# A change to a kernel

A Trainium2 kernel in raw Bass. Each change is traced through the code before it is run; then its result is given, and at the end why.

## The inputs

From the reference program:

~~~python
kernel_name = 'mk_seq_postln_d4_jaxref_r8_2ce64b'
~~~

The reference program's inputs, by name, type and shape:

~~~text
L0_attn_query: float32 [1, 2048, 128]
L0_attn_Wq: float32 [128, 128]
L0_attn_bq: float32 [128]
L0_attn_Wk: float32 [128, 128]
L0_attn_bk: float32 [128]
L0_attn_Wv: float32 [128, 128]
L0_attn_bv: float32 [128]
L0_attn_Wo: float32 [128, 128]
L0_attn_bo: float32 [128]
L0_ffn_router_w: float32 [8, 128]
L0_ffn_router_b: float32 [8]
L0_ffn_w1: float32 [8, 1024, 128]
L0_ffn_b1: float32 [8, 1024]
L0_ffn_w2: float32 [8, 128, 512]
L0_ffn_b2: float32 [8, 128]
L1_attn_Wq: float32 [128, 128]
L1_attn_bq: float32 [128]
L1_attn_Wk: float32 [128, 128]
L1_attn_bk: float32 [128]
L1_attn_Wv: float32 [128, 128]
L1_attn_bv: float32 [128]
L1_attn_Wo: float32 [128, 128]
L1_attn_bo: float32 [128]
L1_attn_decay_param: float32 []
L1_ffn_w1_w: float32 [512, 128]
L1_ffn_w1_s: float32 [512]
L1_ffn_w2_w: float32 [512, 128]
L1_ffn_w2_s: float32 [512]
L1_ffn_h1_w: float32 [512, 512]
L1_ffn_h1_s: float32 [512]
L1_ffn_h2_w: float32 [512, 512]
L1_ffn_h2_s: float32 [512]
L1_ffn_w3_w: float32 [128, 512]
L1_ffn_w3_s: float32 [128]
L2_attn_W_in: float32 [128, 256]
L2_attn_conv_x_w: float32 [4, 1, 128]
L2_attn_conv_x_b: float32 [128]
L2_attn_conv_z_w: float32 [4, 1, 128]
L2_attn_conv_z_b: float32 [128]
L2_attn_W_xdbl: float32 [128, 96]
L2_attn_W_dt: float32 [64, 128]
L2_attn_inv_dt: float32 [128]
L2_attn_D: float32 [128]
L2_attn_W_out: float32 [256, 128]
L2_attn_b_out: float32 [128]
L2_ffn_wqkv: float32 [2, 128, 1536]
L2_ffn_q_scale: float32 [2, 64]
L2_ffn_k_scale: float32 [2, 64]
L2_ffn_wo: float32 [2, 512, 128]
L2_ffn_ln_g: float32 [2, 128]
L2_ffn_ln_b: float32 [2, 128]
L2_ffn_w1: float32 [2, 128, 682]
L2_ffn_b1: float32 [2, 682]
L2_ffn_w2: float32 [2, 341, 128]
L2_ffn_b2: float32 [2, 128]
L3_attn_scaling: float32 [64]
L3_attn_qkv_w: float32 [1536, 128]
L3_attn_qkv_b: float32 [1536]
L3_attn_o_w: float32 [128, 1024]
L3_attn_o_b: float32 [128]
L3_ffn_w1_w: float32 [512, 128]
L3_ffn_w1_s: float32 [512]
L3_ffn_w2_w: float32 [512, 128]
L3_ffn_w2_s: float32 [512]
L3_ffn_h1_w: float32 [512, 512]
L3_ffn_h1_s: float32 [512]
L3_ffn_h2_w: float32 [512, 512]
L3_ffn_h2_s: float32 [512]
L3_ffn_w3_w: float32 [128, 512]
L3_ffn_w3_s: float32 [128]
~~~

## The kernel

This version passes the check below. Parts that the changes do not touch are left out, as marked.

~~~python
from contextlib import ExitStack
import numpy as np
import concourse.bass as bass
from concourse import mybir
F32 = mybir.dt.float32
BF16 = mybir.dt.bfloat16
F16 = mybir.dt.float16
I32 = mybir.dt.int32
U32 = mybir.dt.uint32
ALU = mybir.AluOpType
ACT = mybir.ActivationFunctionType
AX = mybir.AxisListType
T, P, NT, NB = 2048, 128, 16, 4
HID2 = 341
BLK3 = [(0, 128), (128, 128), (256, 85)]
SPEC = [
    ("ident", 128), ("bmask", 128), ("hmask", 16), ("sin", 16), ("cos", 16), ("ones", 128),
    ("b0", 384), ("bo0", 128), ("rb", 8), ("iota8", 8), ("mb1", 64), ("mb2", 128),
    ("l1bq", 1), ("l1bk", 1), ("l1bkv", 256), ("l1bo", 128), ("decay", 1), ("expn", 128), ("tri", 128),
    ("trow", 128), ("scol", 1),
    ("f1s1", 4), ("f1s2", 4), ("f1h1", 4), ("f1h2", 4), ("f1s3", 128),
    ("cxw", 4), ("czw", 4), ("cxb", 1), ("czb", 1), ("invdt", 1), ("Dp", 1), ("bout", 128), ("acol", 16),
# ... lines 23 to 26 left out
OFF, NC = {}, 0
# ... lines 28 to 30 left out
BSPEC = [("identb", 128), ("maskS", 192), ("selB", 2048), ("selC", 2048), ("selm", 1024)]
BOFF, NBC = {}, 0
# ... lines 33 to 36 left out
    def __init__(self, sem):
        self.sem, self.n, self.ops, self.seen = sem, 0, [], {}
    def wait(self, *after):
        for t in after:
            if t is None:
                continue
            if isinstance(t, list):
                self.wait(*t)
                continue
            sem, v = t
            if self.seen.get(id(sem), 0) < v:
                self.seen[id(sem)] = v
                self.ops.append(lambda e, s=sem, n=v: e.wait_ge(s, n))
    def run(self, fn, *after):
        self.wait(*after)
        self.ops.append(fn)
    def do(self, fn, *after):
        self.wait(*after)
        self.n += 1
        self.ops.append(lambda e: fn(e).then_inc(self.sem, 1))
        return (self.sem, self.n)
    @property
    def last(self):
        return (self.sem, self.n)
class Ring:
    def __init__(self, bufs):
        self.bufs, self.free, self.i = bufs, [[] for _ in bufs], 0
    def take(self):
        k = self.i % len(self.bufs)
        self.i += 1
        return k, self.bufs[k], self.free[k]
    def release(self, k, *tokens):
        self.free[k] = list(tokens)
def program(nc, A, out, upto=8):
    ctx = ExitStack()
    with ctx:
        def sb(name, shape, dt=F32):
            return ctx.enter_context(nc.sbuf_tensor(name, shape, dt))
        X = sb("X", [P, NT, P])
        XT = sb("XT", [P, T + 1])
        CB = sb("CB", [P, NC])
        CBB = sb("CBB", [P, NBC], BF16)
# ... lines 79 to 81 left out
        NWK = 21700
        WK = sb("WK", [P, NWK])
        WO2 = sb("WO2", [P, 256])
        XB = sb("XB", [P, 4, P])
        ST = sb("ST", [P, 4, 4, 6])
        MV = sb("MV", [P, 4, 4, 2])
        NR = sb("NR", [P, 3, 256])
        PS = ctx.enter_context(nc.psum_tensor("PS", [P, 8, 512], F32))
        eye = CB[:, OFF["ident"][0]:OFF["ident"][0] + 128]
        def c(name, a=0, b=None, p0=0, p1=P):
            o, w = OFF[name]
            return CB[p0:p1, o + a:o + (w if b is None else b)]
        def cb(name, a=0, b=None, p0=0, p1=P):
            o, w = BOFF[name]
            return CBB[p0:p1, o + a:o + (w if b is None else b)]
        def wk(off, n):
            assert off + n <= NWK, (off, n)
            return WK[:, off:off + n]
        def sem(name):
            return ctx.enter_context(nc.semaphore(name))
        pe, act, dve, pool, sp = (Eng(sem(f"s_{n}")) for n in ("pe", "act", "dve", "pool", "sp"))
        engines = [pe, act, dve, pool, sp]
        def mm(o, l, r, start, stop, *after, sig=False, skip=False):
            f = lambda e: e.matmul(o, l, r, start=start, stop=stop, skip_group_check=skip)
            return pe.do(f, *after) if sig else pe.run(f, *after)
        def tr(o, i, *after, sig=False):
            f = lambda e: e.transpose(o, i, eye)
            return pe.do(f, *after) if sig else pe.run(f, *after)
        def av(o, i, func, *after, bias=0.0, scale=1.0):
            return act.do(lambda e: e.activation(o, i, func, bias=bias, scale=scale), *after)
        def tt(eng, o, a, b, op, *after):
            return eng.do(lambda e: e.tensor_tensor(o, a, b, op), *after)
        def ts(eng, o, a, s1, s2, op0, op1, *after):
            if op1 is None:
                return eng.do(lambda e: e.tensor_scalar(o, a, s1, None, op0), *after)
            return eng.do(lambda e: e.tensor_scalar(o, a, s1, s2, op0, op1), *after)
        def stt(o, a, s, b, op0, op1, *after):
            return dve.do(lambda e: e.scalar_tensor_tensor(out=o, in0=a, scalar=s, in1=b, op0=op0, op1=op1), *after)
        def cp(eng, o, i, *after):
            return eng.do(lambda e: e.tensor_copy(o, i), *after)
        def red(o, i, op, *after, negate=None):
            return dve.do(lambda e: e.tensor_reduce(o, i, AX.X, op, negate=negate), *after)
        def ms(eng, o, v, *after):
            return eng.do(lambda e: e.memset(o, v), *after)
        def rcp(o, i, *after):
            return dve.do(lambda e: e.reciprocal(o, i), *after)
        def load(dst, src, *after):
            s = sem(f"s_ld{load.n}")
            load.n += 1
            sp.run(lambda e: e.dma_start(dst, src).then_inc(s, 16), *after)
            return (s, 16)
        load.n = 0
        def barrier():
            ends = [e.last for e in (pe, act, dve, pool) if e.n]
            for e in (pe, act, dve, pool):
                e.wait(ends)
            return ends
        def rsqrt(o, v, n, slot, *after):
            a, b = NR[:, 0, slot:slot + n], NR[:, 1, slot:slot + n]
            t = dve.do(lambda e: e.tensor_single_scalar(a.bitcast(I32), v.bitcast(I32), 1, ALU.logical_shift_right), *after)
            t = ts(dve, o.bitcast(I32), a.bitcast(I32), -1.0, 1597463007.0, ALU.mult, ALU.add, t)
            for _ in range(3):
                t = tt(dve, a, o, o, ALU.mult, t)
                t = stt(b, a, -0.5, v, ALU.mult, ALU.mult, t)
                t = stt(o, b, 1.5, o, ALU.add, ALU.mult, t)
            return t
        def bank(b, n=512, p0=0, p1=P):
            return PS[p0:p1, b, 0:n]
        x_keep = nc.dram_tensor("x_keep", (P, T), F32, kind="Internal").ap()
# ... lines 151 to 163 left out
        d_f1 = load(W1[:, :], A["f1w"])
        state = {"x": d_x, "free": []}
        def transpose_x(banks, shifted=False):
            ring = Ring(banks)
            done = []
            for b in range(NB):
                k, bk, free = ring.take()
                for j in range(4):
                    t = tr(PS[:, bk, j * 128:(j + 1) * 128], X[:, 4 * b + j, :], d_cb, state["x"], free, sig=(j == 3))
                if not shifted:
                    if b % 2:
                        u = av(XT[:, b * 512:(b + 1) * 512], bank(bk), ACT.Copy, t)
                    else:
                        u = cp(dve, XT[:, b * 512:(b + 1) * 512], bank(bk), t)
                    done.append(u)
                    ring.release(k, u)
                else:
                    u = cp(dve, XT[0:64, b * 512:(b + 1) * 512], bank(bk, p1=64), t)
                    v = av(XT[64:128, b * 512 + 1:(b + 1) * 512 + 1], bank(bk, p0=64), ACT.Copy, t)
                    done.append([u, v])
                    ring.release(k, u, v)
            return done
        def ln_stats(slot, y, tok):
            for j in range(4):
                s = dve.do(lambda e, j=j: e.bn_stats(ST[:, slot, j, :], y[:, j, :]), tok)
            for j in range(4):
                a = dve.do(lambda e, j=j: e.bn_aggr(MV[:, slot, j, :], ST[:, slot, j, :]), s)
            return a
        def ln_scale(slot, n, tok):
            var = NR[:, 2, slot * 4:slot * 4 + 4 * n]
            rs = NR[:, 2, 16 + slot * 4:16 + slot * 4 + 4 * n]
            s = ts(dve, var.rearrange("p (s j) -> p s j", j=4), MV[:, slot:slot + n, :, 1], 1e-5, None, ALU.add, None, tok)
            return rs, rsqrt(rs, var, 4 * n, slot * 4, s)
        def add_bias(row, *after):
            state["x"] = tt(pool, X[:, :, :], X[:, :, :], row.unsqueeze(1).broadcast_to([P, NT, P]), ALU.add, state["x"], pool.last, *after)
        def ln_block(b, src, src_tok, n):
            xs = X[:, 4 * b:4 * b + 4, :]
            t0 = tt(dve, xs, src, xs, ALU.add, src_tok, state["x"])
            a = ln_stats(b, xs, t0)
            if (b + 1) % n:
# ... lines 204 to 208 left out
            for i in range(4 * n):
# ... lines 210 to 212 left out
                else:
                    u = ts(dve, X[:, t, :], X[:, t, :], MV[:, t // 4, t % 4, 0:1], r, ALU.subtract, ALU.mult, s)
            state["normed"] = state.get("normed", []) + [u, v]
            if b == NB - 1:
                state["x"] = state.pop("normed")
            return t0
        def l0_attn():
            wqkv, wo = W2[:, 0:384], W2[:, 384:512]
            Q, K, V = wk(0, 2048).rearrange("p (t f) -> p t f", t=NT), wk(2048, 2048).rearrange("p (t f) -> p t f", t=NT), wk(4096, NT * 129).rearrange("p (t f) -> p t f", t=NT)
            o = 4096 + NT * 129
            TMP = [wk(o + i * 512, 512) for i in range(2)]
# ... lines 224 to 226 left out
            R = wk(o, 576).rearrange("p (s f) -> p s f", s=4)
            o += 576
            QT, CQT = wk(o, 2048), wk(o + 2048, 2048)
            o += 4096
            NUM = [wk(o + i * 288, 288) for i in range(3)]
            o += 864
            AO = wk(o, 2048).rearrange("p (t f) -> p t f", t=NT)
            o += 2048
            SM = [wk(o + i * 64, 64) for i in range(2)]
            o += 128
            AT = QT
# ... lines 238 to 246 left out
            def project(t):
                k, bk, free = ring.take()
                proj[t] = (k, bk, mm(bank(bk, 384), XT[:, t * 128:(t + 1) * 128], wqkv, True, True, d_w2, xt[t // 4], free, sig=True))
            def first(t):
                k, bk, m = proj.pop(t)
                kt, tb, tfree = tmp.take()
                qk = tb[:, 0:256]
                a = tt(dve, qk, PS[:, bk, 0:256], c("b0", 0, 256), ALU.add, m, tfree)
                v = tt(dve, V[:, t, 0:128], PS[:, bk, 256:384], c("b0", 256, 384), ALU.add, m)
                ring.release(k, v, a)
                g = qk.rearrange("p (g d) -> p g d", d=8)
                sm = SM[t % 2]
                a = red(sm[:, 0:32], g, ALU.max, a)
                a = tt(dve, g, g, sm[:, 0:32].unsqueeze(2).broadcast_to([P, 32, 8]), ALU.subtract, a)
                mid[t] = (kt, g, av(qk, qk, ACT.Exp, a), v)
# ... lines 262 to 297 left out
            for b in range(NB):
# ... lines 299 to 301 left out
                s_ = slice(b * 512, (b + 1) * 512)
                u = av(QT[:, s_], bank(bk), ACT.Copy, m)
                w = ts(dve, CQT[:, s_], QT[:, s_], -1.0, 1.0, ALU.mult, ALU.add, u)
                ring.release(k, u)
# ... lines 306 to 310 left out
            def numer(t):
# ... lines 312 to 318 left out
                N = [nb[:, 0:144], nb[:, 144:288]]
# ... lines 320 to 324 left out
            def quotient(t):
                kn, nb, pieces = num.pop(t)
                n2 = nb.rearrange("p (b f) -> p b f", b=2)
                den = n2[:, :, 128:144]
                a = ts(dve, den, den, 1e-6, None, ALU.max, None, pieces)
                a = rcp(den, den, a)
                nv = n2[:, :, 0:128].rearrange("p b (h d) -> p b h d", d=8)
                a = tt(dve, nv, nv, den.unsqueeze(3).broadcast_to([P, 2, 16, 8]), ALU.mult, a)
                a = tt(pool, AO[:, t, :], nb[:, 0:128], nb[:, 144:272], ALU.add, a)
                nr.release(kn, a)
                aod.append(a)
# ... lines 336 to 343 left out
            for b in range(NB):
                k, bk, free = ring.take()
                for j in range(4):
                    m = tr(PS[:, bk, j * 128:(j + 1) * 128], AO[:, 4 * b + j, :], aod[4 * b + j], qt, free, sig=(j == 3))
                u = av(AT[:, b * 512:(b + 1) * 512], bank(bk), ACT.Copy, m, last_q)
                ring.release(k, u)
                ev.append(u)
            ring = Ring([6, 7])
            for b in range(NB):
                k, bk, free = ring.take()
                for j in range(4):
                    t = 4 * b + j
                    m = mm(PS[:, bk, j * 128:(j + 1) * 128], AT[:, t * 128:(t + 1) * 128], wo, True, True, ev[b], rd, free, sig=(j == 3))
                ring.release(k, ln_block(b, PS[:, bk, :].rearrange("p (t f) -> p t f", t=4), m, 4))
        def l0_ffn():
            XH, XL = wk(0, 1024).bitcast(F16), wk(1024, 1024).bitcast(F16)
            WH = [wk(2048 + e * 1536, 768).bitcast(F16) for e in range(8)]
            WL = [wk(2816 + e * 1536, 768).bitcast(F16) for e in range(8)]
            G3 = wk(14336, 1024).bitcast(BF16)
            GS = [wk(15360 + i * 512, 512) for i in range(2)]
            S1 = [wk(16384 + i * 512, 512) for i in range(3)]
            HF = [wk(17920 + i * 512, 512) for i in range(3)]
            HP = [wk(19456 + i * 512, 512).bitcast(F16).rearrange("p (s n) -> p s n", s=2) for i in range(4)]
            o = [19456]
            def small(n, w=8):
                o[0] += n
                return wk(o[0] - n, n).rearrange("p (t e) -> p t e", e=w)
            G, L, M8, IX, IF, O1, RG = (small(128) for _ in range(7))
            GW = small(64, 16)
            GP = small(768, 48).bitcast(BF16)
            MB1, MB2 = wk(21504, 64), wk(21568, 128)
            GT = XT
# ... lines 376 to 378 left out
            for b in range(NB):
                s_ = slice(b * 512, (b + 1) * 512)
                k, bk, free = ring.take()
                for j in range(4):
                    t = tr(PS[:, bk, j * 128:(j + 1) * 128], X[:, 4 * b + j, :], state["x"], free, sig=(j == 3))
                u = av(XT[:, s_], bank(bk), ACT.Copy, t)
                v = av(XH[:, s_], bank(bk), ACT.Copy, t)
                w = tt(dve, XL[:, s_], bank(bk), XH[:, s_], ALU.subtract, v)
                ring.release(k, w)
                xt.append(u)
                xd.append(w)
            def split_parts(e, part):
                for src, o_, n in ((W0[:, e * 1024:(e + 1) * 1024], 0, 256), (W0[:, 8192 + e * 512:8192 + (e + 1) * 512], 1024, 128)):
                    yield src[:, part * n:(part + 1) * n], slice(o_ + part * n, o_ + (part + 1) * n)
            def split_high(e, part):
                for src, q_ in split_parts(e, part):
                    h = av(WH[e][:, q_], src, ACT.Copy, d_moe[e], scale=64.0)
                return h
            def split_low(e, part, h):
                for src, q_ in split_parts(e, part):
                    wd[e].append(stt(WL[e][:, q_], src, 64.0, WH[e][:, q_], ALU.mult, ALU.subtract, h))
# ... lines 400 to 433 left out
            def first(j):
                s_ = slice(j["b"] * 512, (j["b"] + 1) * 512)
                e, kb = j["e"], j["kb"]
                toks = []
                for r_, o_ in ((r1, kb * 128), (r2, 512 + kb * 128)):
                    k, bk, free = r_.take()
                    for i, (wt, x_) in enumerate(((WH, XH), (WL, XH), (WH, XL))):
                        m = mm(bank(bk), wt[e][:, o_:o_ + 128], x_[:, s_], i == 0, i == 2, wd[e], xd, free, sig=(i == 2))
                    toks.append((k, bk, m))
                j["gated"], j["up"] = toks
            def silu(j):
                e, kb = j["e"], j["kb"]
                k1, b1, m1 = j["gated"]
                ks, s1, sf = s1r.take()
                a = av(s1, bank(b1), ACT.Silu, m1, sf, bias=c("mb1", e * 8 + kb, e * 8 + kb + 1), scale=1.0 / 64)
                r1.release(k1, a)
                gs, gd = j["gate"]
                j["s1"] = (ks, s1, tt(pool, s1, s1, gs, ALU.mult, a, gd))
            def hidden(j):
                e, kb = j["e"], j["kb"]
                k2, b2, m2 = j["up"]
                ks, s1, a = j["s1"]
                kh, hf, ff = hfr.take()
                h = stt(hf, bank(b2), MB1[:, e * 8 + 4 + kb:e * 8 + 5 + kb], s1, ALU.add, ALU.mult, m2, a, ff, mb1)
                r2.release(k2, h)
                s1r.release(ks, h)
                kp, hb, pf = hpr.take()
                j["h"] = (kh, hf, kp, hb, av(hb[:, 0, :], hf, ACT.Copy, h, pf))
            def low(j):
                kh, hf, kp, hb, hh = j["h"]
                j["hl"] = tt(dve, hb[:, 1, :], hf, hb[:, 0, :], ALU.subtract, hh)
                hfr.release(kh, j["hl"])
            def second(j):
                e, kb = j["e"], j["kb"]
                _, _, kp, hb, _ = j["h"]
                for i, (wt, hx) in enumerate(((WH, 0), (WL, 0), (WH, 1))):
                    m = mm(j["acc"][1], wt[e][:, 1024 + kb * 128:1024 + (kb + 1) * 128], hb[:, hx, :], False, e == 7 and kb == 3 and i == 2, j["hl"], sig=(i == 2))
                hpr.release(kp, m)
                return m
# ... lines 473 to 477 left out
            for b_ in range(NB):
                s_ = slice(b_ * 512, (b_ + 1) * 512)
                k, bk, free = ring.take()
                for j in range(4):
                    m = tr(PS[0:8, bk, j * 128:(j + 1) * 128], G[:, 4 * b_ + j, :], g, free, sig=(j == 3))
                u = av(GT[0:8, s_], bank(bk, p1=8), ACT.Copy, m)
                ring.release(k, u)
                k, bk, free = ring.take()
                for j in range(4):
                    m = mm(PS[0:96, bk, j * 128:(j + 1) * 128], GP[:, 4 * b_ + j, :], cb("identb"), True, True, gp, d_cbb, free, sig=(j == 3))
                v = av(G3[0:96, s_], bank(bk, p1=96), ACT.Copy, m)
                ring.release(k, v)
                gt.append([u, v])
            for i in range(2):
                ar.release(i, gt)
            for i in range(128 + 3):
                if i < 128:
# ... lines 495 to 497 left out
                    if not kb:
# ... lines 499 to 502 left out
                        kgs, gs, gf = gsr.take()
                        gd = av(gs, bank(bg), ACT.Copy, m, gf)
                        gr.release(kg, gd)
                    if not kb and not e:
# ... lines 507 to 521 left out
                if i >= 3:
                    j = jobs[i - 3]
                    m = second(j)
                    if j["e"] == 7 and j["kb"] == 3:
                        ka_, acc = j["acc"]
                        a = av(XB[:, :, :].rearrange("p t f -> p (t f)"), acc, ACT.Copy, m, state.get("xb"), scale=1.0 / 512)
                        ar.release(ka_, a)
                        kx, bx, fx = gr.take()
                        for q in range(4):
                            m = tr(PS[:, bx, q * 128:(q + 1) * 128], XB[:, q, :], a, fx, sig=(q == 3))
                        state["xb"] = m
                        gr.release(kx, ln_block(j["b"], PS[:, bx, :].rearrange("p (t f) -> p t f", t=4), m, 4))
        def l1_attn():
            w = W2[:, 520:1032]
            QT, KT = wk(0, 2048), wk(2048, 2048)
            K, V = wk(4096, 2048).rearrange("p (t f) -> p t f", t=NT), wk(6144, 2048).rearrange("p (t f) -> p t f", t=NT)
            DT, QD = wk(8192, 128), wk(8320, 2048)
            DROW, SC = wk(10368, 128), wk(10496, 16)
            OT = wk(10896, 2048)
            TM = [wk(12944 + i * 512, 512) for i in range(4)]
# ... lines 542 to 581 left out
            MS = wk(14992, 2048).rearrange("p (t f) -> p t f", t=NT)
            PT = [wk(17040 + i * 512, 512) for i in range(2)]
# ... lines 584 to 602 left out
            def kv_product(p):
                kt, tb, x1, v = mid[p]
                x1 = stt(tb[:, 0:256], tb[:, 0:256], 0.0, tb[:, 256:512], ALU.max, ALU.add, x1)
                x1 = ts(dve, K[:, 2 * p:2 * p + 2, :], two(tb[:, 0:256]), SC[:, 6:7], None, ALU.mult, None, x1, d3)
                tr_.release(kt, x1)
                k, bk, free = ring3.take()
                for j in range(2):
                    t = 2 * p + j
                    m = mm(PS[:, bk, j * 128:(j + 1) * 128], K[:, t, :], V[:, t, :], True, True, x1, v, free, sig=(j == 1))
                mid[p] = (k, bk, m)
                kvd.append(v)
            def kv_state(p, md):
                k, bk, m = mid.pop(p)
                for j in range(2):
                    t = 2 * p + j
                    src = PS[:, bk, j * 128:(j + 1) * 128]
                    if t == 0:
                        md = cp(dve, MS[:, 1, :], src, m)
                    elif t < NT - 1:
                        md = stt(MS[:, t + 1, :], MS[:, t, :], SC[:, 7:8], src, ALU.mult, ALU.add, m, d4, md)
                ring3.release(k, md)
                return md
# ... lines 625 to 635 left out
            def scores(b):
                k, bk, free = rp.take()
                for j in range(4):
                    s_ = slice((4 * b + j) * 128, (4 * b + j + 1) * 128)
                    m = mm(PS[:, bk, j * 128:(j + 1) * 128], KT[:, s_], QT[:, s_], True, True, qd, kd, free, sig=(j == 3))
                kp, pb_, pf = ptr.take()
                a = tt(dve, four(pb_), four(bank(bk)), DT.unsqueeze(1).broadcast_to([P, 4, 128]), ALU.mult, m, d1, pf)
                rp.release(k, a)
                pd[b] = (kp, pb_, a)
            def outputs(b):
# ... lines 646 to 653 left out
                ptr.release(kp, m)
                o_ = av(OT[:, b * 512:(b + 1) * 512], bank(bk), ACT.Copy, m)
                ring.release(k, o_)
                od.append(o_)
# ... lines 658 to 668 left out
        def tern(W, loaded, f):
# ... lines 670 to 708 left out
            for b in range(NB):
# ... lines 710 to 714 left out
                p3 = PS[:, bk, :].rearrange("p (t f) -> p t f", t=4)
                a = tt(dve, XB[:, :, :], p3, c(f + "s3").unsqueeze(1).broadcast_to([P, 4, P]), ALU.mult, m, state.get("xb"))
                ring.release(k, a)
                state["xb"] = ln_block(b, XB[:, :, :], a, 4)
        def mamba():
            w_in, w_x, w_dt = W2[:, 1032:1288], W2[:, 1288:1384], W2[0:64, 1384:1512]
            PX, PZ = wk(0, 2051), wk(2051, 2051)
            o = 4102
            U, ZS = wk(o, 2048), wk(o + 2048, 2048)
            DE, DU = wk(0, 2048), W0[:, 6228:8276]
            LOW = wk(o + 4096, 2048)
            SPL = wk(o + 6144, 1024).bitcast(BF16)
            o += 7168
            RB = [wk(o + i * 2048, 2048) for i in range(5)]
            YA = RB[0]
            CS = [LOW[:, i * 512:(i + 1) * 512] for i in range(4)]
# ... lines 731 to 736 left out
            def project(h, b):
                dst = (PX, PZ)[h]
                k, bk, free = ring.take()
                m = mm(bank(bk), w_in[:, h * 128:(h + 1) * 128], XT[:, b * 512:(b + 1) * 512], True, True, d_w2, xt[b], free, sig=True)
                cd[h, b] = av(dst[:, 1 + b * 512:1 + (b + 1) * 512], bank(bk), ACT.Copy, m)
                ring.release(k, cd[h, b])
            def conv(src, wn, tmp, j, a, n, *after):
                if not j:
                    return ts(dve, tmp[:, a:a + n], src[:, a:a + n], c(wn, 0, 1), None, ALU.mult, None, *after)
                return stt(tmp[:, a:a + n], src[:, a + j:a + j + n], c(wn, j, j + 1), tmp[:, a:a + n], ALU.mult, ALU.add, *after)
            BC = [None] * NB
# ... lines 748 to 752 left out
            def hidden(b):
                s_ = slice(b * 512, (b + 1) * 512)
                a = [cd[0, b], cd[0, min(b + 1, 3)], cd[0, max(b - 1, 0)], z]
                for j in range(4):
                    a = conv(PX, "cxw", RB[4], j, b * 512, 512, a)
                ud[b] = [a, av(U[:, s_], RB[4][:, s_], ACT.Silu, a, bias=c("cxb"))]
            def parts(b):
                s_ = slice(b * 512, (b + 1) * 512)
                k, bk, free = ring.take()
                m = mm(PS[0:64, bk, :], w_x[:, 0:64], U[:, s_], True, True, ud[b], free, sig=True)
                l = av(LOW[0:64, s_], PS[0:64, bk, :], ACT.Copy, m)
                ring.release(k, l)
                k, bk, free = ring.take()
                m = mm(PS[0:32, bk, :], w_x[:, 64:96], U[:, s_], True, True, free, sig=True)
                p32, pm = RB[2][0:32, s_], RB[3][0:32, s_]
                a = av(SPL[0:32, s_], PS[0:32, bk, :], ACT.Copy, m)
                r = tt(dve, p32, PS[0:32, bk, :], SPL[0:32, s_], ALU.subtract, a)
                ring.release(k, r)
                a = av(SPL[32:64, s_], p32, ACT.Copy, r)
                low[b] = (l, av(pm, SPL[32:64, s_], ACT.Copy, a))
            def last_part(b):
                s_ = slice(b * 512, (b + 1) * 512)
                p32, pm = RB[2][0:32, s_], RB[3][0:32, s_]
                l, a = low[b]
                a = tt(dve, p32, p32, pm, ALU.subtract, a)
                BC[b] = [a, l, av(SPL[64:96, s_], p32, ACT.Copy, a)]
            def delta(b):
                s_ = slice(b * 512, (b + 1) * 512)
                k, bk, free = ring.take()
                m = mm(bank(bk), w_dt, LOW[0:64, s_], True, True, BC[b], free, sig=True)
                a = av(E1[:, s_], bank(bk), ACT.Abs, m, iv, bias=inv2)
                r = ts(dve, DE[:, s_], bank(bk), inv2, 0.0, ALU.add, ALU.max, a, [u[0] for u in ud])
                ring.release(k, a, r)
                dd[b] = [a, r]
# ... lines 787 to 801 left out
            for b in range(NB):
# ... lines 803 to 805 left out
                dl.append(tt(dve, DU[:, s_], DE[:, s_], U[:, s_], ALU.mult, a))
            ra, rh = Ring(RB[0:2]), Ring(RB[2:5])
            for r_ in (ra, rh):
                for i in range(len(r_.bufs)):
                    r_.release(i, dl)
# ... lines 811 to 815 left out
            def scale_in(n, b):
                d = st[n]
                if not b:
                    d["h"] = rh.take()
                    d["a"] = ra.take()
                    d["e"] = av(d["a"][1], DE, ACT.Exp, dl, d["a"][2], scale=-float(n + 1))
                s_ = slice(b * 512, (b + 1) * 512)
                k, bk, free = rB.take()
                m = mm(bank(bk), cb("selB", n * 128, (n + 1) * 128), SPL[:, s_], True, True, BC, zs, d_cbb, free, sig=True)
                d["w"] = tt(dve, d["h"][1][:, s_], DU[:, s_], bank(bk), ALU.mult, m, d["h"][2])
                rB.release(k, d["w"])
            def scan(n):
                d = st[n]
                hb, da = d["h"][1], d["a"][1]
                d["s"] = dve.do(lambda e: e.tensor_tensor_scan(hb, da, hb, 0.0, ALU.mult, ALU.add), d["e"], d["w"])
                ra.release(d["a"][0], d["s"])
                d["done"] = []
            def scale_out(n, b):
                d = st[n]
                s_ = slice(b * 512, (b + 1) * 512)
                k, bk, free = rC.take()
                m = mm(bank(bk), cb("selC", n * 128, (n + 1) * 128), SPL[:, s_], True, True, free, sig=True)
                kc, cs, cf = csr.take()
                u = av(cs, bank(bk), ACT.Copy, m, cf, dl)
                rC.release(k, u)
                hb = d["h"][1]
                w_ = tt(pool, hb[:, s_], hb[:, s_], cs, ALU.mult, u, d["s"])
                csr.release(kc, w_)
                d["done"].append(w_)
            def total(n, b):
                if n < 0:
                    return
                d = st[n]
                m = mm(bank(4 + b), eye, d["h"][1][:, b * 512:(b + 1) * 512], n == 0, n == 15, d["done"][b], dd, sig=True)
                if b == 3:
                    rh.release(d["h"][0], m)
                return m
# ... lines 853 to 876 left out
            for b in range(NB):
                s_ = slice(b * 512, (b + 1) * 512)
                ya.append(stt(YA[:, s_], U[:, s_], c("Dp"), bank(4 + b), ALU.mult, ALU.add, m, ra.free[0], zs))
            ring = Ring([0, 1])
            wo = A_wout
            ring.release(0, rB.free[0])
            ring.release(1, rB.free[1])
            for b in range(NB):
                k, bk, free = ring.take()
                for j in range(4):
                    t = 4 * b + j
                    s_ = slice(t * 128, (t + 1) * 128)
                    mm(PS[:, bk, j * 128:(j + 1) * 128], YA[:, s_], wo[0], True, False, ya[b], d_wo2, free)
                    m = mm(PS[:, bk, j * 128:(j + 1) * 128], ZS[:, s_], wo[1], False, True, zd, sig=(j == 3))
                ring.release(k, ln_block(b, PS[:, bk, :].rearrange("p (t f) -> p t f", t=4), m, 4))
        def local_layer(l):
            o0 = l * 3114
            wqkv = W0[:, o0:o0 + 1536]
            wo = W0[:, o0 + 1536:o0 + 2048].rearrange("p (k f) -> p k f", k=4)
            w1 = W0[:, o0 + 2048:o0 + 2730]
            w2 = W0[:, o0 + 2730:o0 + 3114].rearrange("p (k f) -> p k f", k=3)
            o = [0]
            def take(n):
                o[0] += n
                return wk(o[0] - n, n)
            CT = take(2048).rearrange("p (t s d) -> p t s d", t=NT, s=2)
            SN = take(2048).rearrange("p (t s d) -> p t s d", t=NT, s=2)
            QK = [take(1024) for _ in range(2)]
            RO = [take(1024) for _ in range(2)]
            PB = take(1024)
            VV = [take(512).rearrange("p (h d) -> p h d", h=8) for _ in range(5)]
            QT = [take(512).rearrange("p (h n) -> p h n", h=4) for _ in range(2)]
            KZ = [take(1024).rearrange("p (h n) -> p h n", h=8) for _ in range(2)]
            PX = [take(1536).rearrange("p (h n) -> p h n", h=8) for _ in range(2)]
            PT = [take(1536).rearrange("p (h n) -> p h n", h=8) for _ in range(2)]
            OTT = take(512)
            SS, RS_ = take(32), take(32)
            NM = [take(8) for _ in range(2)]
            DEN = [take(16).rearrange("p (s h) -> p s h", s=2) for _ in range(2)]
# ... lines 916 to 924 left out
            if l == 0:
                state["kept"] = load(x_keep, X[:, :, :].rearrange("p t f -> p (t f)"), state["x"])
            z0 = ms(dve, XT[64:128, 0:1], 0.0)
            xt = transpose_x([0, 1], shifted=True)
            ra = Ring([0, 2, 4, 6])
            ra.release(0, xt)
            ra.release(1, xt)
            qkr, ror, qtr, kzr, ptr, vr = Ring(QK), Ring(RO), Ring(QT), Ring(KZ), Ring(PT), Ring(VV)
            tl = [dict() for _ in range(NT)]
            hold = {"OTT": None, "PB": None, "PX": [None, None], "SS": None}
            def s0(t):
                d = tl[t]
                s_ = slice(t * 128, (t + 1) * 128)
                xd = [z0, xt[t // 4], xt[max(t * 128 - 1, 0) // 512]]
                k, bk, free = ra.take()
                mm(bank(bk), XT[:, s_], wqkv[:, 0:512], True, True, d_l2, xd, free)
                m = mm(bank(bk + 1), XT[:, s_], wqkv[:, 512:1024], True, True, sig=True)
                kq, qb_, qf = qkr.take()
                a = av(qb_.rearrange("p (b n) -> p b n", b=2), PS[:, bk:bk + 2, :], ACT.Copy, m, qf)
                ra.release(k, a)
                d["qk"] = (kq, qb_, a)
            def s0b(t):
                d = tl[t]
                kq, qb_, a = d["qk"]
                s_ = slice(t * 128, (t + 1) * 128)
                k, bk, free = ra.take()
                m = mm(bank(bk), XT[:, s_], wqkv[:, 1024:1536], True, True, free, sig=True)
                kv, vb, vf = vr.take()
                v = av(vb, PS[:, bk, :].rearrange("p (h d) -> p h d", h=8), ACT.Copy, m, vf)
                ra.release(k, v)
                d["v"] = (kv, vb, v)
                kr, rbuf, rf = ror.take()
                sq = av(rbuf, qb_, ACT.Square, a, rf)
                d["ro"] = (kr, rbuf, sq)
            def s0v(t):
                d = tl[t]
                kq, qb_, a = d["qk"]
                kr, rbuf, sq = d["ro"]
                ss, rs = SS[:, 0:16], RS_[:, 0:16]
                g = red(ss, rbuf.rearrange("p (h d) -> p h d", h=16), ALU.add, sq, hold["SS"])
                g = ts(dve, ss, ss, 1e-24, None, ALU.max, None, g)
                g = rsqrt(rs, ss, 16, 32, g)
                q4 = qb_.rearrange("p (h d) -> p h d", h=16)
                g = tt(dve, q4, q4, rs.unsqueeze(2).broadcast_to([P, 16, 64]), ALU.mult, g, a)
                hold["SS"] = g
                v = tt(dve, rbuf.rearrange("p (s h d) -> p s h d", s=2, h=8), qb_.rearrange("p (s h d) -> p s h d", s=2, h=8),
                       CT[:, t, :, :].unsqueeze(2).broadcast_to([P, 2, 8, 64]), ALU.mult, g, td)
                q5 = qb_.rearrange("p (s h f d) -> p s h f d", s=2, h=8, f=2)
                p5 = PB.rearrange("p (s h f d) -> p s h f d", s=2, h=8, f=2)
                for hf in range(2):
                    w_ = tt(pool, p5[:, :, :, hf, :], q5[:, :, :, 1 - hf, :],
                            SN[:, t, :, hf * 32:hf * 32 + 32].unsqueeze(2).broadcast_to([P, 2, 8, 32]), ALU.mult, g, td, hold["PB"])
                qkr.release(kq, w_, v)
                d["half"] = [w_, v]
            def s0w(t):
                d = tl[t]
                rbuf = d["ro"][1]
                r = tt(dve, rbuf, rbuf, PB, ALU.add, d["half"])
                hold["PB"] = r
                d["rot"] = r
            def s1(t):
                d = tl[t]
                kr, rbuf, _ = d["ro"]
                k, bk, free = ra.take()
                for j in range(8):
                    m = tr(PS[:, bk + j // 4, (j % 4) * 128:(j % 4 + 1) * 128], rbuf[:, j * 128:(j + 1) * 128], d["rot"], free, sig=(j == 7))
                ror.release(kr, m)
                kq, q_, qf = qtr.take()
                kz, z_, zf = kzr.take()
                a = av(q_, PS[:, bk, :].rearrange("p (h n) -> p h n", h=4), ACT.Copy, m, qf)
                pv = PS[:, bk + 1, :].rearrange("p (h n) -> p h n", h=4)
                z4 = z_.rearrange("p (h a) n -> p h a n", a=2)
                b1 = av(z4[0:64, :, 0, :], pv[0:64, :, :], ACT.Copy, m, zf, zz)
                b2 = av(z4[64:128, :, 1, :], pv[64:128, :, :], ACT.Copy, m, zf, zz)
                ra.release(k, a, b2)
                d["q"], d["k"] = (kq, q_, a), (kz, z_, b2)
            def s2(t, hg):
                d = tl[t]
                _, q_, qd = d["q"]
                _, z_, zd = d["k"]
                nm, px, den = NM[t % 2], PX[t % 2], DEN[t % 2]
                lo = 0 if t else 64
                k, bk, free = ra.take()
                for i in range(4):
                    h = hg * 4 + i
                    b_, c0 = bk + i // 2, (i % 2) * 192
                    mm(PS[:, b_, c0 + lo:c0 + 192], cb("identb"), cb("maskS", lo, 192), True, False, d_cbb, free, qd, zd)
                    if t:
                        mm(PS[:, b_, c0:c0 + 64], q_[:, h // 2, :], tl[t - 1]["k"][1][:, h, 64:128], False, False)
                    m = mm(PS[:, b_, c0 + 64:c0 + 192], q_[:, h // 2, :], z_[:, h, :], False, True, sig=(i == 3))
                src = PS[:, bk:bk + 2, 0:384].rearrange("p b (h n) -> p b h n", h=2)[:, :, :, lo:192]
                r = red(nm[:, hg * 4:hg * 4 + 4], src, ALU.max, m, negate=True)
                for i in range(4):
                    h = hg * 4 + i
                    c0 = (i % 2) * 192
                    src = PS[:, bk + i // 2, c0 + lo:c0 + 192]
                    act.wait(r, hold["PX"][t % 2])
                    a = act.do(lambda e, h=h, src=src: e.activation(px[:, h, lo:192], src, ACT.Exp, bias=nm[:, h:h + 1], scale=1.0, accum_out=den[:, 0, h:h + 1]))
                ra.release(k, a)
                hs = slice(hg * 4, hg * 4 + 4)
                a = rcp(den[:, 1, hs], den[:, 0, hs], a)
                d[("p", hg)] = tt(pool, px[:, hs, lo:192], px[:, hs, lo:192], den[:, 1, hs].unsqueeze(2).broadcast_to([P, 4, 192 - lo]), ALU.mult, a)
                if hg:
                    qtr.release(d["q"][0], m)
                    if t:
                        kzr.release(tl[t - 1]["k"][0], m)
            def s4(t):
                d = tl[t]
                kp, p_, pf = ptr.take()
                px = PX[t % 2]
                for hg in range(2):
                    k, bk, free = ra.take()
                    for i in range(4):
                        h = hg * 4 + i
                        m = tr(PS[:, bk, i * 128:(i + 1) * 128], px[:, h, 64:192], d[("p", hg)], free, sig=(i == 3))
                    hs = slice(hg * 4, hg * 4 + 4)
                    d[("pt", hg)] = av(p_[:, hs, 0:128], bank(bk).rearrange("p (h n) -> p h n", h=4), ACT.Copy, m, pf)
                    if t:
                        for i in range(4):
                            h = hg * 4 + i
                            o_ = PS[64:128, bk + 1, i * 64:(i + 1) * 64]
                            m = mm(o_, px[:, h, 0:64], eye[:, 0:64], True, True, sig=(i == 3))
                        d[("pt", hg)] = av(p_[64:128, hs, 128:192], PS[64:128, bk + 1, 0:256].rearrange("p (h n) -> p h n", h=4), ACT.Copy, m, pf, zz)
                    ra.release(k, d[("pt", hg)])
                hold["PX"][t % 2] = m
                d["pT"] = (kp, p_)
            def s5(t):
                d = tl[t]
                kp, p_ = d["pT"]
                k, bk, free = ra.take()
                for j in range(4):
                    for q in range(2):
                        h = 2 * j + q
                        o_ = PS[64 * q:64 * q + 64, bk, j * 128:(j + 1) * 128]
                        m = mm(o_, d["v"][1][:, h, :], p_[:, h, 0:128], True, True, d[("pt", h // 4)], d["v"][2], free, sig=(h == 7 and not t))
                    if t:
                        for q in range(2):
                            h = 2 * j + q
                            m = mm(PS[64 * q:64 * q + 64, bk, j * 128:j * 128 + 64], tl[t - 1]["v"][1][:, h, :], p_[:, h, 128:192], False, True, sig=(h == 7), skip=True)
                ptr.release(kp, m)
                if t:
                    vr.release(tl[t - 1]["v"][0], m)
                d["ott"] = (k, bk, av(OTT, bank(bk), ACT.Copy, m, hold["OTT"]))
            def s7(t):
                k, bk, a = tl[t]["ott"]
                for j in range(4):
                    m = mm(bank(bk + 1, 128), OTT[:, j * 128:(j + 1) * 128], wo[:, j, :], j == 0, j == 3, a, sig=(j == 3))
                hold["OTT"] = m
                x = tt(dve, X[:, t, :], X[:, t, :], bank(bk + 1, 128), ALU.add, m, xt, state["kept"])
                ra.release(k, x)
                state["x"] = x
            for i in range(NT + 4):
                if 4 <= i:
                    s7(i - 4)
                if 1 <= i <= NT:
                    s0v(i - 1)
                if i < NT:
                    s0(i)
                if 3 <= i < NT + 3:
                    s4(i - 3)
                if i < NT:
                    s0b(i)
                if 3 <= i < NT + 3:
                    s5(i - 3)
                if 1 <= i <= NT:
                    s0w(i - 1)
                if 2 <= i < NT + 2:
                    s2(i - 2, 0)
                if 2 <= i < NT + 2:
                    s2(i - 2, 1)
                if 1 <= i <= NT:
                    s1(i - 1)
            barrier()
            HN = wk(0, 2048)
            FH = [wk(2048 + i * 1536, 1536).rearrange("p (k n) -> p k n", k=3) for i in range(2)]
            GE = [wk(5120 + i * 512, 512) for i in range(3)]
            xt = transpose_x([0, 1], shifted=True)
            r2, r3 = Ring([2, 3, 4, 5]), Ring([6, 7])
            YF = wk(10240, 1024).rearrange("p (s j f) -> p s j f", s=2, j=4)
            yf = [None, None]
            hnd = []
            for b0 in (0, 2):
                held = []
                for sl in range(2):
                    b = b0 + sl
                    k, bk, free = r2.take()
                    for j in range(4):
                        t = 4 * b + j
                        m = tr(PS[:, bk, j * 128:(j + 1) * 128], XT[:, t * 128:(t + 1) * 128], xt[b], xt[max(b - 1, 0)], free, sig=(j == 3))
                    s = ln_stats(sl, PS[:, bk, :].rearrange("p (j f) -> p j f", j=4), m)
                    held.append((k, bk))
                rs, s = ln_scale(0, 2, s)
                for sl in range(2):
                    k, bk = held[sl]
                    for j in range(4):
                        u = ts(dve, YF[:, sl, j, :], PS[:, bk, j * 128:(j + 1) * 128], MV[:, sl, j, 0:1], rs[:, 4 * sl + j:4 * sl + j + 1], ALU.subtract, ALU.mult, s, yf[sl])
                    r2.release(k, u)
                    yf[sl] = u
                for sl in range(2):
                    b = b0 + sl
                    k, bk, free = r3.take()
                    for j in range(4):
                        m = tr(PS[:, bk, j * 128:(j + 1) * 128], YF[:, sl, j, :], yf[sl], free, sig=(j == 3))
                    yf[sl] = m
                    a = av(HN[:, b * 512:(b + 1) * 512], bank(bk), ACT.Identity, m, scale=c("lg", l, l + 1), bias=c("lb", l, l + 1))
                    r3.release(k, a)
                    hnd.append(a)
            if l == 1:
                X5 = wk(8192, 2048)
                d_ = load(X5, x_keep, state["kept"], pe.last, act.last, dve.last, pool.last)
                state["x"] = tt(pool, X[:, :, :], X[:, :, :], X5.rearrange("p (t f) -> p t f", t=NT), ALU.add, d_, xt)
            add_bias(c("fb2", l * 128, (l + 1) * 128), xt)
            ring, ger, fhr, oring = Ring([4, 5, 2, 3]), Ring(GE), Ring(FH), Ring([0, 1])
            for i in range(4):
                ring.release(i, r2.free[(i + 2) % 4])
            oring.release(0, xt)
            oring.release(1, xt)
            for b in range(NB):
                s_ = slice(b * 512, (b + 1) * 512)
                kf, fb, ff = fhr.take()
                hd = []
                for kb, (off, w_) in enumerate(BLK3):
                    k1, b1, f1 = ring.take()
                    m1 = mm(bank(b1, p1=w_), w1[:, HID2 + off:HID2 + off + w_], HN[:, s_], True, True, hnd[b], f1, sig=True)
# ... lines 1149 to 1163 left out
                if l == 0:
                    xs = X[:, 4 * b:4 * b + 4, :]
                    u = tt(dve, xs, pv, xs, ALU.add, m, state["x"])
                    oring.release(k, u)
                else:
                    oring.release(k, ln_block(b, pv, m, 4))
            if l == 0:
                state["x"] = u
        def l3_attn():
            wq, wkv, ow = W1[:, 0:1024], W1[:, 1024:1536], W1[:, 1536:2560].rearrange("p (k f) -> p k f", k=8)
            K1 = wk(0, 4096).bitcast(F16).rearrange("p (g n) -> p g n", g=4)
            K2 = wk(4096, 4096).bitcast(F16).rearrange("p (g n) -> p g n", g=4)
            OT = wk(8192, 4096).rearrange("p (h n) -> p h n", h=8)
            PTB = [wk(12288 + i * 512, 512) for i in range(6)]
            OU = wk(19456, 512)
            QF = [wk(15360 + i * 512, 512) for i in range(2)]
            RC = XB[:, :, :].rearrange("p t f -> p (t f)")
            V = W0[:, 0:4096].rearrange("p (t g d) -> p t g d", t=NT, g=4)
            AC = [W0[:, 4096 + i * 512:4608 + i * 512] for i in range(4)]
            Q1 = [wk(16384 + i * 256, 256).bitcast(F16) for i in range(6)]
            Q2 = [wk(17920 + i * 256, 256).bitcast(F16) for i in range(6)]
            SC, QBS = NR[:, 0, 64:80], NR[:, 0, 80:96]
            PM = [NR[:, 1, 64 + i * 16:80 + i * 16].rearrange("p (t h s) -> p t h s", t=4, h=2) for i in range(2)]
            NM = [NR[:, 1, 128 + i * 4:132 + i * 4].bitcast(BF16).rearrange("p (t h) -> p t h", h=2) for i in range(2)]
            PICK = NR[64:66, 0, 96:98]
# ... lines 1189 to 1238 left out
            def prefetch(job):
# ... lines 1240 to 1244 left out
                def qproj(i):
                    h = 2 * pr + i
                    k, bk, free = misc.take()
                    w_ = WQ2[:, h * 128:(h + 1) * 128]
                    m = mm(bank(bk), w_, XT[:, b * 512:(b + 1) * 512], True, True, xt, free, setup, sig=True)
                    kq, qi, qf = qr[i].take()
                    a = av(Q1[qi], bank(bk), ACT.Identity, m, qf, qbd, scd, scale=scale, bias=QBS[:, h:h + 1])
                    a1 = av(QF[i][0:64, :], bank(bk, p1=64), ACT.Identity, qff[i], scale=scale[0:64, :], bias=QBS[0:64, h:h + 1])
                    misc.release(k, a1)
                    a2 = tt(dve, Q2[qi][0:64, :], QF[i][0:64, :], Q1[qi][0:64, :], ALU.subtract, a1, zq[-1], qf)
                    qff[i] = a2
                    d["q"][i] = (kq, qi, a, a2)
                def maxes(i, t, hf):
                    _, qi, a, _ = d["q"][i]
                    k, bk, free = mr.take()
                    for n in range(2):
                        o_ = hf * 1024 + n * 512
                        m = mm(bank(bk + n), Q1[qi][:, t * 128:(t + 1) * 128], K1[:, g, o_:o_ + 512], True, True, a, kd[g], free, setup, sig=(n == 1))
                    r = red(PM[slot][:, t, i, hf:hf + 1], PS[:, bk:bk + 2, :].rearrange("p b n -> p (b n)"), ALU.max, m)
                    mr.release(k, r)
                    d[("m", i)] = r
                def rowmax():
                    d["nm"] = red(NM[slot], PM[slot], ALU.max, d[("m", 0)], d[("m", 1)], nmr[slot], negate=True)
                def row():
                    r = d["nm"]
                    k, bk, free = misc.take()
                    for t in range(4):
                        m = mm(PS[64:66, bk, t * 128:(t + 1) * 128], NM[slot][:, t, :], cb("identb"), True, True, r, free, sig=(t == 3))
                    nmr[slot] = m
                    for i in range(2):
                        kq, qi, a, a2 = d["q"][i]
                        u = av(Q2[qi][64:66, :], PS[64:66, bk, :], ACT.Copy, m, zq, pick, scale=PICK[:, i:i + 1])
                        d[("r", i)] = [u, a, a2]
                    misc.release(k, u)
# ... lines 1279 to 1287 left out
                def product(j):
                    if not j:
                        h["bank"] = misc.take()
                    k, bk, free = h["bank"]
                    for pr in range(8):
                        m = mm(PS[:, bk, j * 128:(j + 1) * 128], OT[:, pr, j * 128:(j + 1) * 128], ow[:, pr, :], pr == 0, pr == 7, rcf["otd"], free, sig=(j == 3 and pr == 7))
                    rcf["ot"] = m
                def norm():
                    k, bk, _ = h["bank"]
                    misc.release(k, ln_block(b, PS[:, bk, :].rearrange("p (t f) -> p t f", t=4), rcf["ot"], 1))
# ... lines 1298 to 1300 left out
                def den():
                    h["bank"] = misc.take()
                    k, bk, free = h["bank"]
                    for i in range(2):
                        h["m"] = mm(PS[64 * i:64 * i + 64, bk, :], c("ones", 0, 64), ac[i][1], True, True, acd[i], free, sig=True)
                        acr.release(ac[i][0], h["m"])
                def part(j):
                    k, bk, _ = h["bank"]
                    s_ = slice(j * 128, (j + 1) * 128)
                    r = rcp(RC[:, s_], PS[:, bk, s_], h["m"])
                    if j == 3:
                        misc.release(k, r)
                    r = tt(dve, OT[:, pr, s_], OU[:, s_], RC[:, s_], ALU.mult, r, ou, rcf["ot"])
                    rcf["rc"] = rcf["otd"] = r
# ... lines 1315 to 1319 left out
            PREP = {6: (0,), 7: (0, 1), 8: (0, 1), 9: (1,), 10: (0, 1), 11: (1,0), 12: (1, 1), 13: (1,), 14: (1,), 15: (1,)}
            TAIL = (1, 2, 3, 4, 5, 11, 12, 13, 14, 15)
            tail = []
            for ji, job in enumerate(jobs):
# ... lines 1324 to 1330 left out
                def pv(kt, pts):
                    for i, (kp, p_, a) in enumerate(pts):
                        m = mm(PS[64 * i:64 * i + 64, ob, :], V[:, kt, g, :], p_, kt == 0, kt == 15, a, vd[kt], of, sig=True)
                        eng = pool if i else dve
                        if kt == 0:
                            u = cp(eng, ac[i][1], p_, a, ac[i][2], pool.last)
                        else:
                            u = tt(eng, ac[i][1], ac[i][1], p_, ALU.add, a, acd[i])
                        acd[i] = u
                        ptr.release(kp, m, u)
                    return m
# ... lines 1342 to 1365 left out
                m = pv(*pend)
                ou = av(OU, bank(ob), ACT.Copy, m, rcf["rc"])
                orr.release(ko, ou)
                assert not tail and not n1
# ... lines 1370 to 1393 left out
        s_out = sem("s_out")
        sp.run(lambda e: e.dma_start(out.rearrange("(t p) f -> p t f", p=P), X[:, :, :]).then_inc(s_out, 16), state["x"])
        sp.wait((s_out, 16))
        block = ctx.enter_context(nc.Block())
        @block.sync
        def _(eng):
            for op in sp.ops:
                op(eng)
        @block.tensor
        def _(eng):
            for op in pe.ops:
                op(eng)
        @block.scalar
        def _(eng):
            for op in act.ops:
                op(eng)
        @block.vector
        def _(eng):
            for op in dve.ops:
                op(eng)
        @block.gpsimd
        def _(eng):
            for op in pool.ops:
                op(eng)
def cols(v):
    return np.ascontiguousarray(v.reshape(-1, P).T)
def rows(v):
    return np.broadcast_to(v.reshape(1, -1), (P, v.size))
def tall(a):
    k = a.shape[0] // P
    return np.ascontiguousarray(a.reshape(k, P, -1).transpose(1, 0, 2).reshape(P, -1))
def pad_rows(a, n=P):
    o = np.zeros((n,) + a.shape[1:], a.dtype)
    o[:a.shape[0]] = a
    return o
def twice(a):
    return np.concatenate([a, a], 0)
# ... lines 1431 to 1524 left out
def kernel(**inputs):
    import concourse.bacc as _bacc
    from concourse.bass_utils import run_bass_kernel_spmd as _run
    arrays = lay_out({k: np.asarray(v) for k, v in inputs.items()})
    nc = _bacc.Bacc("TRN2", target_bir_lowering=False, num_devices=1)
    aps = {k: nc.dram_tensor(f"in_{k}", v.shape, mybir.dt.from_np(v.dtype), kind="ExternalInput").ap() for k, v in arrays.items()}
    out = nc.dram_tensor("out_0", (T, P), F32, kind="ExternalOutput").ap()
    program(nc, aps, out)
    r = _run(nc, [{f"in_{k}": v for k, v in arrays.items()}], core_ids=[0])
    return r.results[0]["out_0"].reshape(1, T, P)
~~~

## The check

Each version is built for the chip and then run in the instruction-level simulator with its race detector on. The run must end, and the outputs must be finite and agree with the reference within bounds. A version can fail by a data race, a semaphore race, a deadlock, NaN or inf, wrong values, a read of memory that it has not written, or a refusal by the build. The simulator fills memory that was never written with NaN and refuses most reads of bytes that still belong to an earlier tile.

## Change 1, to the kernel above

~~~diff
--- before.py
+++ after.py
@@ -1073,24 +1073,23 @@
                 x = tt(dve, X[:, t, :], X[:, t, :], bank(bk + 1, 128), ALU.add, m, xt, state["kept"])
                 ra.release(k, x)
                 state["x"] = x
-            for i in range(NT + 4):
-                if 4 <= i:
-                    s7(i - 4)
+            for i in range(NT + 5):
+                if 5 <= i:
+                    s7(i - 5)
                 if 1 <= i <= NT:
                     s0v(i - 1)
+                if 4 <= i < NT + 4:
+                    s4(i - 4)
                 if i < NT:
                     s0(i)
-                if 3 <= i < NT + 3:
-                    s4(i - 3)
+                if 4 <= i < NT + 4:
+                    s5(i - 4)
                 if i < NT:
                     s0b(i)
-                if 3 <= i < NT + 3:
-                    s5(i - 3)
                 if 1 <= i <= NT:
                     s0w(i - 1)
                 if 2 <= i < NT + 2:
                     s2(i - 2, 0)
-                if 2 <= i < NT + 2:
                     s2(i - 2, 1)
                 if 1 <= i <= NT:
                     s1(i - 1)
~~~

### Trace

1. The diff, in order.
 - `range(NT + 4)` becomes `range(NT + 5)`, so i runs 0..20.
 - `s7(i - 4)` becomes `s7(i - 5)`. It touches OTT, bank `bk + 1` of the ring slot held since s5, X, and ring `ra`.
 - `s4` moves to lag 4 and is placed before `s0(i)`. It touches PX, PT, `hold["PX"]` and two `ra` slots.
 - `s5` moves to lag 4 and is placed between `s0(i)` and `s0b(i)`. It touches PT, VV, OTT and one `ra` slot that it does not release.
 - The second `if 2 <= i < NT + 2` is folded into the first, with `s2(i - 2, 1)` unchanged.

2. Loop ends. The last trip is i = 20: s7(15) runs, while `4 <= i < 20` excludes s4 and s5, and s4(15) and s5(15) ran at i = 19. At i = 5, s7(0) reads `tl[0]["ott"]`, which s5(0) set at i = 4. Every tile gets all its stages once.

3. PX with two buffers and a longer lag. Does s2(t) overwrite PX[t % 2] before s4(t-2) has read it? s2(2) runs at i = 4, and s4(0) runs earlier in the same trip, setting `hold["PX"][t % 2] = m`. The Exp does `act.wait(r, hold["PX"][t % 2])` with s4(0)'s last matmul. In a middle trip, i = 10, s4(6) precedes s2(8), both on PX[0]. The Trainium skill's TensorE page states that matmuls start and complete in program order, so the last token covers the earlier transposes. Closed.

4. NM and DEN follow PX. s2(t)'s `red(nm...)` waits on its score matmul, which PE issues after s4(t-2). That s4 waited on `d[("p", hg)]`, a Pool product behind `rcp`, which is behind the Exp. The old bias reads and DEN reads are finished. Closed by the wait on `d[("p", hg)]`.

5. VV has five buffers. s0b(i) takes slot i % 5, last held by V[i-5]. That is released by s5(i-4) through `vr.release(tl[t - 1]["v"][0], m)`. At i = 5, s5(1) releases V[0] and then s0b(5) takes slot 0. At i = 15, s5(11) releases V[10] before s0b(15). The placement of s5 before s0b gives exactly this. At i = 4, s0b(4) takes fresh slot 4. Closed.

6. KZ, QT, RO and QK. Their takes and releases are in s1, s2, s0, s0b and s0v, whose relative order is unchanged. PT is taken in s4 and released in s5 of the same trip. Closed.

7. OTT. s5(t) writes it after `hold["OTT"]`, set by s7(t-1). At i = 5, s7(0) comes at the head and s5(1) later, so the copy waits for the right matmul. Closed.

8. Ring `ra = Ring([0, 2, 4, 6])`, four bank pairs. All stages release their slot before returning except s5, whose slot is released only by s7 at the head of the next trip. `take` has no check for a held slot; it returns whatever `self.free[k]` holds. How many takes fall between s5 and s7? In the old order s5 was followed by s2, s2, s1: three takes, then s7. In the new order s5 is followed by s0b, s2, s2, s1: four takes. With four slots the fourth is s5's own.

9. Real slots for the new order.
 - i = 0: s0 0, s0b 1.
 - i = 1: s0 2, s0b 3, s1(0) 0.
 - i = 2: s0 1, s0b 2, s2 3, s2 0, s1(1) 1.
 - i = 3: s0 2, s0b 3, s2 0, s2 1, s1(2) 2.
 - i = 4: s4 3 and 0, s0 1, s5(0) 2, s0b 3, s2 0, s2 1, s1(3) 2.
 s5(0) and s1(3) both hold slot 2, banks 4 and 5. A full trip has 8 takes, so this repeats for later trips up to i = 16.

10. Do other waits order these uses all the same? s1(3) transposes into banks 4 and 5 after `d["rot"], free`. `free` is the stale list from s1(2), two ACT copies of trip 3. `d["rot"]` is a VectorE add issued in s0w(3), behind `d["half"]` and older work. Neither names `av(OTT, bank(bk), ACT.Copy, m, hold["OTT"])` of s5(0), the ACT read of bank 4. On PE in between: s0b waits for slot 3's token (s4's ACT copy), s2 for slot 0's (s4's second) and slot 1's (s0's ACT copy). All three are issued on ACT before the OTT copy. `qd, zd` in s2 come from trip 3. So PE's write of bank 4 is not ordered after ACT's read of it.

11. The other half. At i = 5, s7(0) is the next PE work after s1(3): `m = mm(bank(bk + 1, 128), OTT[...], wo[:, j, :], j == 0, j == 3, a, ...)` with bk = 4, so it writes bank 5, columns 0..127. Its only wait is `a`, the OTT copy of trip 4. s1(3)'s `b1` and `b2` read `PS[:, bk + 1, :]`, the same bank 5, on ACT after s1(3)'s last transpose and after the `a` copy of bank 4. s1's `ra.release(k, a, b2)` sets tokens that s7 never looks at, since s7 does not take a slot. PE can therefore overwrite the keys of head pair 0 while, or before, ACT copies them into KZ. No other PE instruction with a wait stands between s1(3) and s7(0).

12. Does the PSUM side excuse it? The Trainium skill's PSUM page says a TensorE write and a ScalarE read of one bank and quadrant at once raise a collision, and that nothing arbitrates; it asks for a semaphore guard per bank. Here there is none, and even the bytes overlap.

13. Deadlock. The stale tokens in `free[2]` are already issued, and every other token used is emitted earlier in program order, so no cycle forms. No new operand or space is added, so a build refusal has no source.

14. Weighing. PX, VV and OTT close through their tokens. The `ra` ring does not: s1 reuses the banks held by s5, first at i = 4 in layer `l == 0`. The unordered pairs include ACT's OTT read against s1's transposes, and s7's matmul write of bank 5 against ACT's `b1`/`b2` reads. The second is missing its order on every schedule. Wrong values could follow as well, but the race detector should meet the unordered accesses first. The forecast is a data race on PSUM.

Verdict before the run: it fails with a data race (chance of passing: 3 in 100).

### Result

The version failed with a data race.

~~~text
PsumBankConflict: PSUM bank conflict (core 0): PE WRITE(PS) and the earlier Activation READ(PS) both use PSUM bank 4, partitions 0-31, and nothing orders them: the earlier instruction is Activation instruction #683 and engine PE is only synchronized with Activation instructions through #682.
Prior Instruction I-13905 : ACT Activation wait:S[s_pe]>=868 out=[dt.float32@WK_set+20992:[[21700, 128], [1, 512]]] in=[dt.float32@PS_set+2048:[[4096, 128], [1, 512]], 0, 1, 0] func=ActivationFunctionType.Copy  update:S[s_act]++1
Current Instruction I-3175 :  PE Matmult wait:S[s_dve]>=1315 out=[dt.float32@PS_set+2048:[[4096, 128], [1, 128]]] in=[dt.float32@CB_set:[[3301, 128], [1, 128]], dt.float32@WK_set+7168:[[21700, 128], [1, 128]]] start_tensor_calc=True stop_tensor_calc=True is_transpose=True tile_size=(128, 128) tile_position=(0, 0) 
~~~

## Trying a fix

Step 10 found it: Activation #683 (I-13905) is the `OTT` copy reading bank 4, PE's I-3175 is `s1(3)`'s first transpose, ordered only through #682. No slot may stay held across trips: `s5` must release after its copy, and `s7` take its own, which also cures step 11.

~~~diff
--- before.py
+++ after.py
@@ -1065,9 +1065,12 @@
                 if t:
                     vr.release(tl[t - 1]["v"][0], m)
-                d["ott"] = (k, bk, av(OTT, bank(bk), ACT.Copy, m, hold["OTT"]))
+                a = av(OTT, bank(bk), ACT.Copy, m, hold["OTT"])
+                ra.release(k, a)
+                d["ott"] = a
             def s7(t):
-                k, bk, a = tl[t]["ott"]
+                a = tl[t]["ott"]
+                k, bk, free = ra.take()
                 for j in range(4):
-                    m = mm(bank(bk + 1, 128), OTT[:, j * 128:(j + 1) * 128], wo[:, j, :], j == 0, j == 3, a, sig=(j == 3))
+                    m = mm(bank(bk + 1, 128), OTT[:, j * 128:(j + 1) * 128], wo[:, j, :], j == 0, j == 3, a, free, sig=(j == 3))
                 hold["OTT"] = m
                 x = tt(dve, X[:, t, :], X[:, t, :], bank(bk + 1, 128), ALU.add, m, xt, state["kept"])
~~~

Every `ra` user now releases before it returns, so each of the nine takes in a full trip finds its slot's latest tokens. `s1(3)` waits for the `OTT` copy, and `s7` for its slot's last reader. Those tokens belong to instructions already emitted, so no cycle is expected. No memory is added. PX, VV, PT and OTT keep their order. The remaining risk is another lag-4 hazard that the first failure hid. Chance of passing: 94 in 100.

The patched version passed the check.

The patched version passed, with change 1's lags and placements kept; a chip has not run it. It cures the fault: the `OTT` copy now guards its banks, and `s7` waits for its own slot. The release and the new take were not tested apart. "No slot may stay held across trips" is too strong: the passing kernel held one over three takes.

## Why change 1 failed

The code sets the rule: `take` does not check for a held slot, so a slot's token protects it only once released. Before the change `s0b` ran ahead of `s5`, leaving three takes before `s7` in a ring of four. The PSUM page says a TensorE write with a ScalarE read of one bank and quadrant at once raises an error. A chip is exposed too, when the two overlap or the write lands before the read (not run).

The trace in hindsight. Steps 8 to 10 decided it: the take count, the slot table and the missing token. Step 9's bound is false if trip 16 is meant to be included: `s0` and `s0b` stop after i = 15, so trip 16 has six takes, with `s5` on slot 1 and `s1` on slot 0; the eight-take trips are i = 4 to 15. Step 11's second fault, `s7` writing bank 5 against `b1` and `b2`, was not reported, since the run stopped at bank 4. The patched version lacks it, because `s7` takes a slot and waits on `free`. The result settles step 10's question whether another wait orders the pair. These steps needed no left-out lines.

To carry over. When pipeline stages are reordered around a ring whose `take` does not check for held slots, count the takes between a stage that keeps its slot and the stage that releases it. That count must stay below the number of slots, unless other waits order every use of a slot that is taken again while held.
